# Attention, expert feed-forward, state-space scan and gated MLP per batch

A Trainium2 kernel in raw Bass, and a series of changes to it. Each change is traced through the code, then its result is given.

The kernel runs an attention block and an expert feed-forward block for a batch and leaves the result in xresB. A state-space stage then normalises xresB, scans it and stores the batch to x_ssm, and a later MLP phase reads it back. A prologue prepares batch 0, a hardware loop of B - 1 turns runs `attention(turn + 1)` and `feed_forward(turn + 1, x_read)` beside `ssm(turn, x_read)`, and a tail finishes the last batch. Every stage is a generator that asks for an engine with the events it needs; `interleave` picks the next request by time and rank, and each event is a semaphore count. Events that cross a turn go through `ended`, `carried` and `loop.before`.

## The inputs

The reference program's inputs, by name, type and shape:

~~~text
L0_attn_x: float32 [8, 512, 256]
L0_attn_ln_g: float32 [256]
L0_attn_ln_b: float32 [256]
L0_attn_W_hidden: float32 [256, 1024]
L0_attn_b_hidden: float32 [1024]
L0_attn_W_qk: float32 [256, 512]
L0_attn_b_qk: float32 [512]
L0_attn_os_gamma: float32 [2, 512]
L0_attn_os_beta: float32 [2, 512]
L0_attn_W_out: float32 [512, 256]
L0_attn_b_out: float32 [256]
L0_ffn_router_w: float32 [8, 256]
L0_ffn_router_bias: float32 [8]
L0_ffn_sw1: float32 [256, 512]
L0_ffn_sw3: float32 [256, 512]
L0_ffn_sw2: float32 [512, 256]
L0_ffn_ew1: float32 [8, 256, 256]
L0_ffn_ew2: float32 [8, 256, 256]
L0_c: float32 [8, 256]
L0_wmod: float32 [256, 1536]
L1_attn_W_in: float32 [256, 1024]
L1_attn_conv_w: float32 [4, 1, 512]
L1_attn_conv_b: float32 [512]
L1_attn_W_x: float32 [512, 96]
L1_attn_W_dt: float32 [64, 512]
L1_attn_b_dt: float32 [512]
L1_attn_A_log: float32 [512, 16]
L1_attn_D: float32 [512]
L1_attn_W_out: float32 [512, 256]
L1_ffn_w1_w: float32 [1024, 256]
L1_ffn_w1_s: float32 [1024]
L1_ffn_w2_w: float32 [1024, 256]
L1_ffn_w2_s: float32 [1024]
L1_ffn_h1_w: float32 [1024, 1024]
L1_ffn_h1_s: float32 [1024]
L1_ffn_h2_w: float32 [1024, 1024]
L1_ffn_h2_s: float32 [1024]
L1_ffn_w3_w: float32 [256, 1024]
L1_ffn_w3_s: float32 [256]
L1_c: float32 [8, 256]
L1_wmod: float32 [256, 1536]
~~~

## The kernel

This version passes the check below. Parts that the changes do not touch are left out, as marked.

~~~python
from contextlib import ExitStack
import concourse.bass as bass
from concourse import mybir
F32 = mybir.dt.float32
F32R = mybir.dt.float32r
U32 = mybir.dt.uint32
ALU = mybir.AluOpType
ACT = mybir.ActivationFunctionType
AX = mybir.AxisListType
P = 128
class Counts:
    def __init__(self):
        self.per_turn, self.last, self.kinds = {}, {}, []
class Event:
    def __init__(self, sem=None, value=None, at=0.0):
        self.sem, self.value, self.at = sem, value, at
    @property
    def pending(self):
        return self.sem is None
def filled(event, sem, value, at):
    event = event or Event()
    event.sem, event.value, event.at = sem, value, at
    return event
def copy_event(event, into):
    return filled(into, event.sem, event.value, event.at)
class Lane:
    def __init__(self, name, engine, sem, cost, loop):
        self.name, self.e, self.sem, self.cost, self.loop = name, engine, sem, cost, loop
        self.restart()
    def restart(self):
        self.count, self.seen, self.clock, self.table = 0, {}, 0.0, None
    def done(self, instruction, cost=None, into=None):
        instruction.then_inc(self.sem, 1)
        self.count += 1
        self.clock += self.cost if cost is None else cost
        return filled(into, self.sem, self.count, self.clock + SIGNAL_US)
    def wait(self, *events):
        for event in sorted((e for e in events if e is not None), key=lambda e: -e.value):
            if event.value <= self.seen.get(event.sem.name, NEVER):
# ... lines 40 to 43 left out
NEVER = -1 << 30
class Loop:
    def __init__(self):
        self.turn, self.counts = None, None
    def value(self, event):
        if self.turn is None:
            return event.value
        per_turn = self.counts.per_turn.get(event.sem.name, 0)
        return (self.turn + 1) * per_turn + event.value
    def before(self, key):
        if self.turn is None or self.counts is None:
            return []
        return [Event(e.sem, e.value - self.counts.per_turn.get(e.sem.name, 0))
                for e in self.counts.last.get(key, [])]
class Load:
    def __init__(self, sem):
        self.sem = sem
        self.restart()
    def restart(self):
        self.count = 0
    def start(self, lane, out, in_, into=None):
        lane.e.dma_start(out, in_).then_inc(self.sem, 16)
        self.count += 16
        return filled(into, self.sem, self.count, lane.clock + 3.0)
class Bank:
    def __init__(self, tensor):
        self.t, self.held, self.last_read = tensor, False, None
    @property
    def free(self):
        return self.last_read
    @free.setter
    def free(self, event):
        self.held, self.last_read = False, event
class Ring:
    def __init__(self, banks):
        self.banks = banks
    def best(self):
        left = [bank for bank in self.banks if not bank.held]
        return min(left, key=lambda bank: bank.free.at if bank.free else 0.0) if left else None
TABLE_US = 1.3
SAME_US = 0.1
SIGNAL_US = 0.13
def holds(lane, table):
    return table is None or lane.table == table or (table == ACT.Exp and lane.table == ACT.Ln)
class Request:
    def __init__(self, lane, events, table, ring, laid=()):
        self.lane, self.events, self.table, self.ring = lane, [e for e in events if e is not None], table, ring
        self.laid = [e for e in laid if e is not None]
    def answer(self):
        bank = self.ring.best() if self.ring is not None else None
        if bank is not None:
            bank.held = True
        return bank
# ... lines 97 to 107 left out
class Choice:
    def __init__(self, choices, events):
        self.requests = [(Request(lane, events, None, None), cost) for lane, cost, _ in choices]
        self.handicaps = [handicap for *_, handicap in choices]
    def start(self):
        if self.requests[0][0].start() is None:
            return None
        return self.best()[0].start()
    def best(self):
        return min(zip(self.requests, self.handicaps), key=lambda r: r[0][0].start() + r[0][1] + r[1])[0]
    def answer(self):
        request, cost = self.best()
        return request.lane, cost
def at(lane, *events, table=None, apart=False, ring=None, laid=()):
    bank = yield Request(lane, events, table, ring, laid)
    lane.wait(*events, bank and bank.free)
    if apart:
        lane.e.nop(nofuse=True)
    if not holds(lane, table):
        lane.clock += TABLE_US
        lane.table = table
    return bank
def either(choices, *events):
    lane, cost = yield Choice(choices, events)
    lane.wait(*events)
    return lane, cost
def start(*stages):
    yield stages
def chain(*stages):
    for stage in stages:
        yield from stage
def urgency(rank):
    yield rank
def interleave(*stages):
    heads = []
    def advance(stage, answer, place, rank):
        started = []
        while True:
            try:
                asked = stage.send(answer)
            except StopIteration:
                break
            if isinstance(asked, (Request, Choice)):
                heads.insert(place, (stage, asked, rank))
                place += 1
                break
            if isinstance(asked, int):
                rank, answer = asked, None
                continue
            started += asked
            answer = None
        for other in started:
            place = advance(other, None, place, rank)
        return place
    for stage in stages:
        advance(stage, None, len(heads), 1)
    while heads:
        ready = [(when // SAME_US, rank, when, n) for n, (_, asked, rank) in enumerate(heads) if (when := asked.start()) is not None]
        *_, n = min(ready)
        stage, asked, rank = heads.pop(n)
        advance(stage, asked.answer(), n, rank)
def adaln_kernel(nc, ins, out, counts):
    B, S, D = ins["L0_attn_x"].shape
    TT = S // P
    KD = D // P
    HID = ins["L0_attn_W_hidden"].shape[1] // 2
    KH = HID // P
    HS = ins["L0_ffn_sw1"].shape[1]
    KS = HS // P
    E, _, HR = ins["L0_ffn_ew1"].shape
    KR = HR // P
    INTER = ins["L1_attn_W_in"].shape[1] // 2
    KI = INTER // P
    NST = ins["L1_attn_A_log"].shape[1]
    DTR = ins["L1_attn_W_dt"].shape[0]
    KC = ins["L1_attn_conv_w"].shape[1]
    PAD = KC - 1
    DH = ins["w1_T"].shape[1]
    KF = DH // P
    HC = KI // 2
    EPS = 1e-5
    NMOD = 6
    SA, CA, GA, SB_, CB, GB = range(NMOD)
    FIRST, MIDDLE, LAST = range(3)
    PASS = 0.215
    def scratch(name, shape):
        return nc.dram_tensor(name, shape, F32, kind="Internal").ap()
# ... lines 195 to 197 left out
    def token_tiles(dram):
        return dram.rearrange("b (t p) d -> b p t d", p=P)
    def k_tiles(weights):
        return weights.rearrange("(k p) n -> p k n", p=P)
    def over_partitions(vector):
        return vector.partition_broadcast(P)
    x_in_v, x_ssm_v, out_v = map(token_tiles, (ins["L0_attn_x"], x_ssm, out))
    with ExitStack() as top:
        def sem(name):
            return top.enter_context(nc.semaphore(name))
        loop = Loop()
        PE = Lane("pe", nc.tensor, sem("pe_done"), 6 * PASS, loop)
        ACTE = Lane("act", nc.scalar, sem("act_done"), 0.55, loop)
        DVE = Lane("dve", nc.vector, sem("dve_done"), 0.68, loop)
        POOL = Lane("pool", nc.gpsimd, sem("pool_done"), 1.25, loop)
        SP = Lane("sp", nc.sync, sem("sp_done"), 0.1, loop)
        lanes = (PE, ACTE, DVE, POOL, SP)
        queues = {}
        def queue(kind):
            if kind not in queues:
                queues[kind] = Load(sem("dma_" + kind))
            return queues[kind]
        def dma(kind, out_, in_, into=None):
            return queue(kind).start(SP, out_, in_, into)
        banks = [Bank(top.enter_context(nc.psum_tensor(f"bank{i}", [P, 512], F32))) for i in range(8)]
        ended = {}
        def carried(key):
            return ended.get(key) or loop.before(key)
        def restart():
# ... lines 227 to 231 left out
        def all_sems():
            return [x.sem for x in (*lanes, *queues.values())]
        def join():
            for q in queues.values():
                if q.count:
                    SP.wait(Event(q.sem, q.count))
            nc.all_engine_barrier()
            for s in all_sems():
                nc.sync.sem_clear(s)
            nc.all_engine_barrier()
            restart()
        def turns(name, n, lay_out):
            known = counts.setdefault(name, Counts())
            for kind in known.kinds:
                queue(kind)
            join()
            for s in all_sems():
                if known.per_turn.get(s.name):
                    nc.sync.sem_inc(s, known.per_turn[s.name])
            nc.all_engine_barrier()
            with nc.Fori(0, n) as turn:
                loop.turn, loop.counts = turn, known
                for k, bank in enumerate(banks):
                    bank.free = (loop.before(f"bank{k}") or [None])[0]
                lay_out(turn)
                for k, bank in enumerate(banks):
                    if bank.free is not None:
                        ended[f"bank{k}"] = [bank.free]
            loop.turn = None
            known.per_turn = {x.sem.name: x.count for x in (*lanes, *queues.values())}
            known.last = dict(ended)
            known.kinds = [kind for kind, q in queues.items() if q.count]
            for q in queues.values():
                if q.count:
                    nc.sync.wait_ge(q.sem, (n + 1) * q.count)
            nc.all_engine_barrier()
            for s in all_sems():
                nc.sync.sem_clear(s)
            nc.all_engine_barrier()
            restart()
        def sb_in(stack):
            return lambda name, shape, dt=F32: stack.enter_context(nc.sbuf_tensor(name, shape, dt))
# ... lines 274 to 276 left out
        class Norm:
            def __init__(self, name, sb):
                self.stat6 = sb(f"{name}_stat6", [P, TT, 6])
                self.stat = sb(f"{name}_stat", [P, TT, 2])
                self.veps = sb(f"{name}_veps", [P, TT])
                self.rstd = sb(f"{name}_rstd", [P, TT])
        def layernorm(norm, x, xhat, x_ready, xhat_free=None):
            yield from at(DVE, x_ready)
            for t in range(TT):
                s6 = DVE.done(nc.vector.bn_stats(norm.stat6[:, t, :], x[:, t, :]), 0.33)
            yield from at(DVE, s6, apart=True)
            for t in range(TT):
                s2 = DVE.done(nc.vector.bn_aggr(norm.stat[:, t, :], norm.stat6[:, t, :]), 0.08)
            yield from at(DVE, s2)
            v = DVE.done(nc.vector.tensor_scalar(norm.veps[:, :], norm.stat[:, :, 1], EPS, None, ALU.add), 0.08)
            yield from at(POOL, v)
            r = POOL.done(nc.gpsimd.tensor_tensor(norm.rstd[:, :], norm.veps[:, :], minus_half[:, :], ALU.pow), 1.0)
            yield from at(DVE, r, xhat_free)
            for t in range(TT):
                done = DVE.done(nc.vector.tensor_scalar(xhat[:, t, :], x[:, t, :], norm.stat[:, t, 0:1],
                                                        norm.rstd[:, t:t + 1], ALU.subtract, ALU.mult), 0.4)
            return done
        def split(full, hi, lo, *ready, into=(None, None)):
            yield from at(DVE, *ready)
            h = DVE.done(nc.vector.tensor_copy(hi, full), 0.34, into=into[0])
            yield from at(DVE, h)
            return h, DVE.done(nc.vector.tensor_tensor(lo, full, hi.bitcast(F32), ALU.subtract), into=into[1])
        def modulated_T(ring, src, src_ready, scale, bias, full, hi, lo, *free):
            parts = [(Event(), Event(), Event()) for _ in range(KD)]
            def feature_tile(k):
                bank = yield from at(PE, src_ready, ring=ring)
                for t in range(TT):
                    i = nc.tensor.transpose(bank.t[:, t * P:(t + 1) * P], src[:, t, k * P:(k + 1) * P], ident[:, :])
                turned = PE.done(i, 1.2)
                yield from at(ACTE, turned, *free)
                m = ACTE.done(nc.scalar.activation(full[:, k, :], bank.t[:, :], ACT.Identity,
                                                   bias=bias(k), scale=scale(k)), into=parts[k][0])
                bank.free = m
                yield from split(full[:, k, :], hi[:, k, :], lo[:, k, :], m, *free, into=parts[k][1:])
            yield from start(*(feature_tile(k) for k in range(KD)))
            return parts
        def of_all(parts):
            return [event for part in parts for event in part]
        def split_product(out_, lhs, rhs, nk):
# ... lines 321 to 337 left out
        def pair_of(tile, pair):
            return tile[:, 2 * pair:2 * pair + 2, :]
        def bank_pair(bank):
            return bank.t[:, :].rearrange("p (t d) -> p t d", t=2)
# ... lines 342 to 351 left out
        def rounded(weights, places):
            free, events = [None] * len(places), []
            width = DH
            for name, dst in weights:
                tiles = width // dst.shape[2]
                for k in range(0, dst.shape[1], tiles):
                    n = len(events) % len(places)
                    place = places[n][:, :, :].rearrange("p a b -> p (a b)").rearrange("p (k n) -> p k n", k=tiles)
                    yield from at(SP, free[n])
                    got = dma(f"stage{n}", place, k_tiles(ins[name])[:, k:k + tiles, :])
                    lane, cost = yield from either([(ACTE, 1.1, 0.0), (DVE, 0.65, 0.0)], got)
                    part = dst[:, k:k + tiles, :]
                    free[n] = lane.done(nc.scalar.activation(part, place, ACT.Copy) if lane is ACTE
                                        else nc.vector.tensor_copy(part, place), cost)
                    events.append(free[n])
            return events
# ... lines 368 to 378 left out
        with ExitStack() as stack:
            sb = sb_in(stack)
            def rows_of(place, n):
                return place.rearrange("p (k n) -> p k n", k=n)
# ... lines 383 to 546 left out
            rt_small = sb("rt_small", [P, 4, TT])
            xresB = sb("xresB", [P, TT, D])
            hTH = sb("hTH", [P, KD, S], F32R)
            hTL = sb("hTL", [P, KD, S], F32R)
            gaB = sb("gaB", [P, D])
            colsB = sb("colsB", [P, NMOD * KD])
            RAW = KI * (PAD + S)
# ... lines 554 to 566 left out
            tokB = dt[:, 0:2, :].rearrange("p a (t d) -> p (a t) d", d=D)
            u = sb("u", [P, KI, S])
            xhatB = u[:, 0:2, :].rearrange("p a (t d) -> p (a t) d", d=D)
            hT = u[:, 2:4, :]
            bcb = sb("bcb", [P, 2, 2, S])
            ringA, ringB = Ring(banks[0:5]), Ring(banks[5:8])
            def w_cols(parts, k, c, w=P):
                return parts[0][:, k, c:c + w], parts[1][:, k, c:c + w]
            def rb(which):
                return rowsA[:, which:which + 1, :].broadcast_to([P, TT, D])
            def col(which, k):
                return colsA[:, which * KD + k:which * KD + k + 1]
            up_got, down_got = {}, {}
            def fetch(e, *free):
                yield from at(SP, *free)
                for kind, which, got, name in (("up", 0, up_got, "L0_ffn_ew1"), ("down", 1, down_got, "L0_ffn_ew2")):
                    dma(f"A_{kind}{e % 2}", w_e[:, e % 2, which, :].rearrange("p (k n) -> p k n", n=HR if which == 0 else D),
                        k_tiles(ins[name][e]), into=got[e])
            def attention(b):
                yield from at(SP, *carried("A.x2"))
                x_got = dma("A_x", xresA[:, :, :], x_in_v[b])
                rows_got = [dma("A_rows", rowsA[:, 0:3, :], mod_rows[0, b, 0:3].partition_broadcast(P)),
                            dma("A_gb", rowsA[:, 3:4, :], mod_rows[0, b, 5:6].partition_broadcast(P))]
                cols = dma("A_cols", colsA[:, :], mod_cols[0, b])
                yield from at(SP, x_got, *carried("A.experts"))
                os_got = [dma(f"A_os{j}", os_rows[:, j, :, :], ins["os_rows"][j].partition_broadcast(P)) for j in range(2)]
                n1 = yield from layernorm(normA, xresA, xhatA, x_got)
                yield from at(DVE, n1, *rows_got)
                m1 = DVE.done(nc.vector.tensor_tensor(h_tok[:, :, :], xhatA, rb(1), ALU.mult), 1.2)
                yield from at(DVE, m1)
                h_ready = DVE.done(nc.vector.tensor_tensor(h_tok[:, :, :], h_tok[:, :, :], rb(0), ALU.add), 1.2)
                n2 = yield from layernorm(normA, h_tok, xhatA, h_ready, m1)
                parts = yield from modulated_T(ringA, xhatA, n2, lambda k: lnc[:, 0, k:k + 1],
                                               lambda k: lnc[:, 1, k:k + 1], nT, nTH, nTL, *carried("A.experts"))
                qk_ready = [(Event(), Event()) for _ in range(TT)]
                scaled = [(Event(), Event()) for _ in range(TT)]
                def qk_tile(t):
                    bank = yield from at(PE, *of_all(parts), ring=ringA)
                    made = split_product(bank.t[:, :], lambda k: (nTH[:, k, t * P:(t + 1) * P], nTL[:, k, t * P:(t + 1) * P]),
                                         lambda k: w_cols(w_qk, k, 0, HID), KD)
                    tmp = tmpA[:, t % 2, :]
                    yield from at(DVE, made, *(scaled[t - 2] if t >= 2 else []))
                    biased = DVE.done(nc.vector.tensor_tensor(tmp, bank.t[:, :], bqk_row[:, :], ALU.add))
                    bank.free = biased
                    yield from at(ACTE, biased, table=ACT.Silu)
                    act = ACTE.done(nc.scalar.activation(tmp, tmp, ACT.Silu))
                    for which, lane, dst in ((0, DVE, q_tok), (1, POOL, k_tok)):
                        yield from start(scale_tile(t, act, which, lane, dst[:, t, :], tmp))
                def scale_tile(t, act, which, lane, dst, tmp):
                    yield from at(lane, act, *os_got)
                    m = lane.done(lane.e.tensor_tensor(dst, tmp, os_rows[:, which, 0, :], ALU.mult), into=scaled[t][which])
                    yield from at(lane, m)
                    lane.done(lane.e.tensor_tensor(dst, dst, os_rows[:, which, 1, :], ALU.add), into=qk_ready[t][which])
                yield from start(*(qk_tile(t) for t in range(TT)))
                for e in range(2):
                    up_got[e], down_got[e] = Event(), Event()
                    yield from fetch(e, *of_all(qk_ready))
                sims, exps = [Event() for _ in range(KH)], [Event() for _ in range(KH)]
                def sim_tile(d):
                    bank = yield from at(PE, *of_all(qk_ready), ring=ringA)
                    for t in range(TT):
                        i = nc.tensor.matmul(bank.t[:, :], q_tok[:, t, d * P:(d + 1) * P], k_tok[:, t, :],
# ... lines 629 to 638 left out
                def hidden_tile(d, half, dst):
                    bank = yield from at(PE, *of_all(parts), ring=ringA)
                    made = split_product(bank.t[:, :], lambda k: w_cols(w_hid, k, half * HID + d * P),
                                         lambda k: (nTH[:, k, :], nTL[:, k, :]), KD)
# ... lines 643 to 646 left out
                def hidden_tiles():
                    for d in range(KH):
                        for half, dst in ((0, v_T), (1, g_T)):
                            yield from hidden_tile(d, half, dst)
                yield from start(*(sim_tile(d) for d in range(KH)), hidden_tiles())
                yield from at(DVE, *exps)
                rc = DVE.done(nc.vector.reciprocal(rsum[:, :], esum[:, :]), 0.1)
                yield from at(DVE, rc)
                asum = DVE.done(nc.vector.tensor_tensor(attn_sum[:, :], esum[:, :], rsum[:, :], ALU.mult), 0.1)
                gated = []
                for d in range(KH):
                    yield from at(DVE, asum, *hidden[d])
                    gated.append(DVE.done(nc.vector.scalar_tensor_tensor(
                        out=v_T[:, d, :], in0=v_T[:, d, :], scalar=attn_sum[:, d:d + 1], in1=g_T[:, d, :],
                        op0=ALU.mult, op1=ALU.mult)))
                yield from at(POOL, n2)
                i1 = POOL.done(nc.gpsimd.tensor_tensor(h_tok[:, :, :], h_tok[:, :, :],
                                                       bout_row[:, None, :].broadcast_to([P, TT, D]), ALU.add), 2.4)
                made = [Event() for _ in range(TT // 2)]
                outs = yield from token_product(ringA, lambda k: v_T[:, k, :], lambda k: w_o[:, k, :], KH, D, *gated, made=made)
                wo_done = made[-1]
                for n, (bank, ev) in enumerate(zip(outs, made)):
                    hp, xp = pair_of(h_tok, n), pair_of(xresA, n)
                    yield from at(DVE, ev, i1)
                    i2 = DVE.done(nc.vector.tensor_tensor(hp, hp, bank_pair(bank), ALU.add))
                    bank.free = i2
                    yield from at(DVE, i2)
                    i3 = DVE.done(nc.vector.tensor_tensor(hp, hp, rowsA[:, 2:3, :].broadcast_to([P, 2, D]), ALU.mult))
                    yield from at(DVE, i3)
                    x1 = DVE.done(nc.vector.tensor_tensor(xp, xp, hp, ALU.add))
                ended["A.x1"] = [x1]
                ended["A.wo"] = [wo_done]
                ended["A.cols"] = [cols]
                ended["A.gb"] = rows_got[1:]
                ended["A.weights"] = [up_got[0], down_got[0], up_got[1], down_got[1]]
            def feed_forward(b, xresB_free=None):
                (x1,), (wo_done,), (cols,), (gb_got,) = (carried(f"A.{key}") or [None] for key in ("x1", "wo", "cols", "gb"))
                up_got[0], down_got[0], up_got[1], down_got[1] = carried("A.weights") or [None] * 4
                n3 = yield from layernorm(normA, xresA, xhatA, x1)
                yield from at(ACTE, cols)
                parts = yield from modulated_T(ringA, xhatA, n3, lambda k: col(CB, k), lambda k: col(SB_, k),
                                               nT, nTH, nTL, wo_done)
                rbank = yield from at(PE, *(part[0] for part in parts), ring=ringA)
                for t in range(TT):
                    for k in range(KD):
                        i = nc.tensor.matmul(rbank.t[:, t * E:(t + 1) * E], nT[:, k, t * P:(t + 1) * P], w_router[:, k, :],
                                             start=(k == 0), stop=(k == KD - 1))
                routed = PE.done(i, 0.8)
                scores_sig = rt[:, 0, :, :]
                yield from at(ACTE, routed, table=ACT.Sigmoid)
                sig = ACTE.done(nc.scalar.activation(
                    scores_sig, rbank.t[:, 0:TT * E].rearrange("p (t e) -> p t e", t=TT), ACT.Sigmoid), 0.2)
                rbank.free = sig
                def route():
                    sg, sel, oh1, oh2, msk, scored, comb, ix = (rt[:, j, :, :] for j in (0, 1, 3, 4, 5, 6, 7, 8))
                    small = 0.1
                    yield from at(DVE, sig)
                    a = DVE.done(nc.vector.tensor_tensor(sel, sg, rbias_row[:, None, :].broadcast_to([P, TT, E]), ALU.add), small)
                    yield from at(DVE, a, apart=True)
                    for t in range(TT):
# ... lines 707 to 716 left out
                    yield from at(DVE, a)
                    a = DVE.done(nc.vector.tensor_tensor(msk, oh1, oh2, ALU.add), small)
                    yield from at(DVE, a)
                    a = DVE.done(nc.vector.tensor_tensor(scored, msk, sg, ALU.mult), small)
                    yield from at(DVE, a)
                    den, ok, rden, half_ = (rt_small[:, j, :] for j in range(4))
                    a = DVE.done(nc.vector.tensor_reduce(den, scored, AX.X, ALU.add), small)
                    yield from at(DVE, a)
                    DVE.done(nc.vector.tensor_scalar(ok, den, 1e-9, None, ALU.is_gt), small)
                    DVE.done(nc.vector.tensor_scalar(half_, den, 1e-9, 0.5, ALU.is_le, ALU.mult), small)
                    a = DVE.done(nc.vector.tensor_scalar(den, den, 1e-9, None, ALU.add), small)
                    yield from at(DVE, a)
                    a = DVE.done(nc.vector.reciprocal(rden, den), small)
# ... lines 730 to 735 left out
                    yield from at(DVE, a)
                    DVE.done(nc.vector.tensor_tensor(comb, scored, msk, ALU.add), small, into=comb_ready)
                s_parts = [Event() for _ in range(KS)]
                def shared_tile(m):
# ... lines 740 to 753 left out
                def shared():
                    yield from start(*(shared_tile(m) for m in range(KS)))
                    made = [Event() for _ in range(TT // 2)]
                    outs = yield from token_product(ringA, lambda k: s_act[:, k, :], lambda k: w_s2[:, k, :], KS, D,
                                                    *s_parts, made=made)
                    for n, (bank, ev) in enumerate(zip(outs, made)):
                        yield from at(ACTE, ev, x1)
                        bank.free = ACTE.done(nc.scalar.activation(pair_of(h_tok, n), bank_pair(bank), ACT.Copy),
                                              into=summed[0][2 * n])
                        copy_event(summed[0][2 * n], summed[0][2 * n + 1])
                acts = [[Event() for _ in range(KR)] for _ in range(E)]
                downs = [[Event() for _ in range(TT // 2)] for _ in range(E)]
                def experts_up():
                    for e in range(E):
                        for m in range(KR):
                            bank = yield from at(PE, *(part[0] for part in parts), up_got[e], ring=ringA)
                            for k in range(KD):
                                c = k * HR + m * P
# ... lines 772 to 784 left out
                            yield from start(fetch(e + 2, downs[e][-1]))
                def weighted(e, outs):
                    for n, (bank, ev) in enumerate(zip(outs, downs[e])):
                        for j in range(2):
                            t = 2 * n + j
                            yield from at(DVE, ev, comb_ready, summed[e][t], summed[0][t])
                            DVE.done(nc.vector.scalar_tensor_tensor(
                                out=h_tok[:, t, :], in0=bank.t[:, j * D:(j + 1) * D], scalar=rt[:, 7, t, e:e + 1],
                                in1=h_tok[:, t, :], op0=ALU.mult, op1=ALU.add), 0.4, into=summed[e + 1][t])
                        bank.free = summed[e + 1][t]
                for e in range(2, E):
                    up_got[e], down_got[e] = Event(), Event()
                yield from start(shared(), route(), experts_up(), experts_down())
                yield from at(DVE, *summed[E])
                ended["A.experts"] = downs[-1]
                yield from at(DVE, gb_got)
                a = DVE.done(nc.vector.tensor_tensor(h_tok[:, :, :], h_tok[:, :, :], rb(3), ALU.mult), 1.2)
                yield from at(DVE, a, xresB_free)
                x2 = DVE.done(nc.vector.tensor_tensor(xresB[:, :, :], xresA[:, :, :], h_tok[:, :, :], ALU.add), 1.2)
                ended["A.x2"] = [x2]
            input_lanes = [(POOL, 2.35, 0.0), (DVE, 1.15, 0.0)]
            sum_lanes = [(POOL, 2.35, 0.0), (DVE, 1.15, 2.0)]
            def ssm(b, x_read):
                yield from urgency(FIRST)
                ga_got = dma("B_ga", gaB[:, :], mod_rows[1, b, GA].partition_broadcast(P))
                cols = dma("B_cols", colsB[:, :], mod_cols[1, b])
                def col(which, k):
                    return colsB[:, which * KD + k:which * KD + k + 1]
                y_last, out_read, stored_before = carried("B.y"), carried("B.out"), carried("B.stored")
                yield from at(POOL, *y_last, apart=True)
                pad_zero = POOL.done(nc.gpsimd.memset(raw[:, :, 0:PAD], 0.0), 0.1)
                yield from at(DVE, *y_last)
                n1 = yield from layernorm(normB, xresB, xhatB, *carried("A.x2") or [None])
                yield from at(ACTE, cols, *out_read, *y_last)
                parts = yield from modulated_T(ringB, xhatB, n1, lambda k: col(CA, k), lambda k: col(SA, k), hT, hTH, hTL)
                hs = [Event() for _ in range(KI)]
                gates = [Event() for _ in range(KI)]
                def conv_tile(c):
                    bank = yield from at(PE, *of_all(parts), ring=ringB)
                    made = split_product(bank.t[:, :], lambda k: w_cols(w_in, k, c * P),
                                         lambda k: (hTH[:, k, :], hTL[:, k, :]), KD)
                    yield from at(ACTE, made)
                    bank.free = rw = ACTE.done(nc.scalar.activation(raw[:, c, PAD:], bank.t[:, :], ACT.Copy))
                    o = cv[:, c % 2, :]
                    yield from at(DVE, rw, pad_zero, hs[c - 2] if c >= 2 else None)
                    a = DVE.done(nc.vector.tensor_scalar(o, raw[:, c, 0:S], conv_w[:, 0, c:c + 1], None, ALU.mult), 0.4)
                    for tap in range(1, KC):
                        yield from at(DVE, a)
                        a = DVE.done(nc.vector.scalar_tensor_tensor(
                            out=o, in0=raw[:, c, tap:tap + S], scalar=conv_w[:, tap, c:c + 1], in1=o,
                            op0=ALU.mult, op1=ALU.add))
                    yield from at(ACTE, a, table=ACT.Silu)
                    ACTE.done(nc.scalar.activation(hcv[:, c, :], cv[:, c % 2, :], ACT.Silu, bias=conv_b[:, c:c + 1]), into=hs[c])
                def gate_tile(c):
                    bank = yield from at(PE, *of_all(parts), ring=ringB)
                    made = split_product(bank.t[:, :], lambda k: w_cols(w_in, k, INTER + c * P),
                                         lambda k: (hTH[:, k, :], hTL[:, k, :]), KD)
                    yield from at(ACTE, made, table=ACT.Silu)
                    bank.free = ACTE.done(nc.scalar.activation(gate[:, c, :], bank.t[:, :], ACT.Silu), into=gates[c])
                yield from start(*(conv_tile(c) for c in range(KI)), chain(*(gate_tile(c) for c in range(KI))))
                ts_ready, bc_ready = Event(), Event()
                def dt_inputs():
# ... lines 847 to 902 left out
                exped, input_made, scanned, weighed, summed = ([Event() for _ in range(steps)] for _ in range(5))
                def of_step(events, step):
                    return events[step] if step >= 0 else None
                def spread(rows, which, readers):
                    for n in range(NST):
                        bank = yield from at(PE, bc_ready, ring=ringB)
# ... lines 909 to 911 left out
                        yield from at(ACTE, md, *(of_step(readers, (n - 2) * halves + h) for h in range(halves)))
                        bank.free = ACTE.done(nc.scalar.activation(bcb[:, n % 2, which, :], bank.t[:, :], ACT.Copy), into=rows[n])
                def decays():
                    for step in range(steps):
# ... lines 916 to 928 left out
                def scans():
                    for step in range(steps):
                        sv = st[:, step % 3, :, :]
                        yield from at(DVE, input_made[step], exped[step], zeroed)
                        DVE.done(nc.vector.tensor_tensor_scan(flat(sv), flat(dA[:, step % 2, :, :]), flat(sv), 0.0,
                                                              ALU.mult, ALU.add), 1.1, into=scanned[step])
                def weighings():
                    for step in range(steps):
# ... lines 937 to 940 left out
                def sums():
                    for step in range(steps):
                        half = step % halves
                        yv = y[:, half * HC:(half + 1) * HC, :]
                        lane, cost = yield from either(sum_lanes, weighed[step], of_step(summed, step - halves), y_ready)
                        lane.done(lane.e.tensor_tensor(yv, yv, st[:, step % 3, :, :], ALU.add), cost, into=summed[step])
                yield from start(spread(b_rows, 0, input_made), spread(c_rows, 1, weighed), decays(), scans(), weighings(),
                                 inputs(), sums())
                yield from at(DVE, *summed[-halves:], *gates)
                ended["B.y"] = summed[-halves:]
                yield from urgency(FIRST)
                for c in range(0, KI, 2):
                    yg = DVE.done(nc.vector.tensor_tensor(y[:, c:c + 2, :], y[:, c:c + 2, :], gate[:, c:c + 2, :], ALU.mult), 1.2)
                made = [Event() for _ in range(TT // 2)]
                outs = yield from token_product(ringB, lambda k: y[:, k, :], lambda k: w_out[:, k, :], KI, D, yg, made=made)
                ended["B.out"] = made[-1:]
                for n, (bank, ev) in enumerate(zip(outs, made)):
                    tp, xp = pair_of(tokB, n), pair_of(xresB, n)
                    yield from at(DVE, ev, ga_got)
                    a = DVE.done(nc.vector.tensor_tensor(tp, bank_pair(bank), gaB[:, None, :].broadcast_to([P, 2, D]), ALU.mult))
                    bank.free = a
                    yield from at(DVE, a)
                    a = DVE.done(nc.vector.tensor_tensor(tp, tp, xp, ALU.add), into=x_read if n else None)
                yield from at(SP, a)
                ended["B.stored"] = [dma("B_store", x_ssm_v[b], tokB)]
            interleave(chain(attention(0), feed_forward(0)))
            def layer0_and_ssm(turn):
                x_read = Event()
                interleave(chain(attention(turn + 1), feed_forward(turn + 1, x_read)), ssm(turn, x_read))
            turns("layer0_and_ssm", B - 1, layer0_and_ssm)
            def first_mlp_weights():
                yield from urgency(LAST + 1)
                for j, name in enumerate(("w1_s", "w2_s", "h1_s", "h2_s")):
                    dma("w", sc_in[:, j, :], ins[f"L1_ffn_{name}"])
                dma("w", s3_row[:, :], over_partitions(ins["L1_ffn_w3_s"]))
                yield from rounded((("w1_T", w1), ("h1_T", h1), ("w3_T", w3)), [nT, rowsA, tmpA])
            interleave(ssm(B - 1, Event()), first_mlp_weights())
            join()
        with ExitStack() as stack:
            sb = sb_in(stack)
            w2 = sb("w2", [P, KD, DH], F32R)
            h2 = sb("h2", [P, KF, DH], F32R)
            xres = [sb(f"xresM{i}", [P, TT, D]) for i in range(2)]
            gbM = [sb(f"gbM{i}", [P, D]) for i in range(2)]
            xhat = sb("xhatM", [P, TT, D])
            hTM = sb("hTM", [P, KD, S])
            hTH = sb("hTHM", [P, KD, S], F32R)
            hTL = sb("hTLM", [P, KD, S], F32R)
            colsM = sb("colsM", [P, NMOD * KD])
            normM = Norm("normM", sb)
            silu_w1 = sb("silu_w1", [P, 2, S])
            up_full = sb("up_full", [P, 2, S])
            mid_full = sb("mid_full", [P, 2, S])
            f_H = [sb(f"f_H{i}", [P, KF, S], F32R) for i in range(2)]
            f_L = [sb(f"f_L{i}", [P, KF, S], F32R) for i in range(2)]
# ... lines 996 to 1006 left out
            def two_before(tiles, m, before):
                return (tiles if m >= 2 else before)[m - 2]
            def mlp_up(b, slot, stored, front_before, halves_before, up_before, f_read, front, got, halves, up_read, w2_got):
                yield from at(SP, stored)
                x_got = dma(f"M_x{slot}", xres[slot][:, :, :], x_ssm_v[b])
                dma(f"M_gb{slot}", gbM[slot][:, :], mod_rows[1, b, GB].partition_broadcast(P), into=got)
                yield from at(SP, *front_before)
                cols = dma("M_cols", colsM[:, :], mod_cols[1, b])
                def col(which, k):
                    return colsM[:, which * KD + k:which * KD + k + 1]
                yield from at(DVE, *front_before, up_before)
                n1 = yield from layernorm(normM, xres[slot], xhat, x_got)
                yield from at(ACTE, cols, *front_before)
                parts = yield from modulated_T(ring_up, xhat, n1, lambda k: col(CB, k), lambda k: col(SB_, k),
                                               hTM, hTH, hTL)
                yield from at(PE, *of_all(parts))
                for part, event in zip(of_all(parts), front):
                    copy_event(part, event)
                for m in range(KF):
                    bank = yield from at(PE, ring=ring_up)
                    md = ternary(bank, w1, m, hTH, hTL, KD, parts)
                    yield from at(ACTE, md, *two_before(halves, m, halves_before), table=ACT.Silu)
                    a1 = ACTE.done(nc.scalar.activation(silu_w1[:, m % 2, :], bank.t[:, :], ACT.Silu, scale=sc_in[:, 0, m:m + 1]))
                    bank.free = a1
                    bank = yield from at(PE, *w2_got, ring=ring_up)
                    md = ternary(bank, w2, m, hTH, hTL, KD, parts, into=up_read if m == KF - 1 else None)
                    yield from start(gate_and_split(m, bank, md, a1, f_read, halves, halves_before))
            def gate_and_split(m, bank, md, a1, f_read, halves, halves_before):
# ... lines 1035 to 1085 left out
            def mlp(downs, ups, *beside, w2_got=()):
                state = {key: [carried("M." + key) or [None] * size] for key, size in LEFT.items()}
                def new(*keys):
                    for key in keys:
                        state[key].append([Event() for _ in range(LEFT[key])])
                def now(key):
                    return state[key][-1]
                def before(key):
                    return state[key][-2]
                stages = []
# ... lines 1096 to 1110 left out
            LEFT = {"front": 3 * KD, "halves": 2 * KF, "got": 1, "up_read": 1, "h1_read": 1, "h2_read": 1,
                    "lasts": 2 * KF, "summed": KF, "stored": 1}
            def pairs(events):
                return list(zip(events[::2], events[1::2]))
            w2_got = [Event() for _ in range(KD)]
# ... lines 1116 to 1126 left out
TURNED = {"router_T": "L0_ffn_router_w", "w1_T": "L1_ffn_w1_w", "w2_T": "L1_ffn_w2_w",
          "h1_T": "L1_ffn_h1_w", "h2_T": "L1_ffn_h2_w", "w3_T": "L1_ffn_w3_w"}
PER_FEATURE = ["L0_attn_ln_g", "L0_attn_ln_b", "L0_attn_b_hidden", "L1_attn_conv_w", "L1_attn_conv_b",
               "L1_attn_b_dt", "L1_attn_D", "L1_ffn_w1_s", "L1_ffn_w2_s", "L1_ffn_h1_s", "L1_ffn_h2_s"]
def kernel(**inputs):
# ... lines 1132 to 1147 left out
    def program(counts):
        nc = bacc.Bacc("TRN2", target_bir_lowering=False, num_devices=1)
        aps = {name: nc.dram_tensor(name, a.shape, mybir.dt.from_np(a.dtype), kind="ExternalInput").ap()
               for name, a in arrays.items()}
        out = nc.dram_tensor("x_out", inputs["L0_attn_x"].shape, F32, kind="ExternalOutput").ap()
# ... lines 1153 to 1160 left out
~~~

## The check

Each version is built for the chip and then run in the instruction-level simulator with its race detector on. The run must end, and the outputs must be finite and agree with the reference within bounds. A version can fail by a data race (a PSUM bank conflict among them), a semaphore race, a deadlock, NaN or inf, wrong values, a read of memory that it has not written, or a refusal by the build. The simulator fills memory that was never written with NaN and refuses most reads of bytes that still belong to an earlier tile.

## Change 1, to the kernel above

~~~diff
--- before.py
+++ after.py
@@ -676,7 +676,6 @@
                     x1 = DVE.done(nc.vector.tensor_tensor(xp, xp, hp, ALU.add))
                 ended["A.x1"] = [x1]
                 ended["A.wo"] = [wo_done]
-                ended["A.cols"] = [cols]
                 ended["A.gb"] = rows_got[1:]
                 ended["A.weights"] = [up_got[0], down_got[0], up_got[1], down_got[1]]
             def feed_forward(b, xresB_free=None):
@@ -974,7 +973,9 @@
                     dma("w", sc_in[:, j, :], ins[f"L1_ffn_{name}"])
                 dma("w", s3_row[:, :], over_partitions(ins["L1_ffn_w3_s"]))
                 yield from rounded((("w1_T", w1), ("h1_T", h1), ("w3_T", w3)), [nT, rowsA, tmpA])
-            interleave(ssm(B - 1, Event()), first_mlp_weights())
+            x_read = Event()
+            interleave(chain(attention(B - 1), feed_forward(B - 1, x_read), first_mlp_weights()),
+                       chain(ssm(B - 2, x_read), ssm(B - 1, Event())))
             join()
         with ExitStack() as stack:
             sb = sb_in(stack)
~~~

The change stops attention from recording cols under ended["A.cols"], and replaces the tail's single ssm(B - 1) with attention(B - 1) and feed_forward(B - 1) ahead of first_mlp_weights, beside ssm(B - 2) and ssm(B - 1). Two things are to be checked: whether feed_forward's activations read colsA only after the A_cols load has landed, and whether xresB holds batch B - 2 when the tail's ssm(B - 2) reads it.

SP issues `A_cols` and later, behind a wait on `x_got`, the two `A_os` loads; each fills a 128-partition tile, so each uses 16 DMA engines. The Trainium skill's page "DMA: Bandwidth & Descriptors" states that an engine's semaphore increment lands after every earlier write of that engine. DVE waits for `os_got` in `scale_tile`, and ACTE follows through `n3` and the transposes, so colsA has landed though `cols` is now None.

`turns("layer0_and_ssm", B - 1, layer0_and_ssm)` is unchanged, so xresB leaves the loop holding batch B - 1, and the tail's `ssm(B - 2, x_read)` works on the wrong batch. Values are compared only after the run.

The final add of `ssm(B - 2, x_read)` fills `x_read`, which releases that stage's store and feed_forward's write alike. The ssm chain ranks FIRST, 0 against 1, and goes first: `ssm(B - 1, Event())` finds no event of the unissued write in `carried("A.x2")`, so its `bn_stats` read xresB at once. The write then waits for `a` and `xresB_free` only. Both run on DVE, but no semaphore wait orders the write behind those reads: a data race on xresB.

Verdict: it fails with a data race.

Result: the version failed with a data race.

~~~text
RaceCondition: Single-core race (core 0)
WRITE(xresB) without proper synchronization with prior op READ(xresB) which is DVE instruction #2357, but this WRITE is only synchronized with DVE instructions through #2356.
Prior Instruction I-5493 : DVE BNStats out=[dt.float32@normB_stat6_set:[[24, 128], [1, 6]]] in=[dt.float32@xresB_set:[[1024, 128], [1, 256]]]  update:S[dve_done]++1
Current Instruction I-5498 : DVE TensorTensor wait:S[dve_done]>=270 out=[dt.float32@xresB_set:[[1024, 128], [1, 1024]]] in=[dt.float32@xresA_set:[[1024, 128], [1, 1024]], dt.float32@h_tok_set:[[1024, 128], [1, 1024]]] op=AluOpType.add  update:S[dve_done]++1
~~~

## Change 2, to the kernel above

~~~diff
--- before.py
+++ after.py
@@ -582,7 +582,7 @@
                 for kind, which, got, name in (("up", 0, up_got, "L0_ffn_ew1"), ("down", 1, down_got, "L0_ffn_ew2")):
                     dma(f"A_{kind}{e % 2}", w_e[:, e % 2, which, :].rearrange("p (k n) -> p k n", n=HR if which == 0 else D),
                         k_tiles(ins[name][e]), into=got[e])
-            def attention(b):
+            def attention_input(b):
                 yield from at(SP, *carried("A.x2"))
                 x_got = dma("A_x", xresA[:, :, :], x_in_v[b])
                 rows_got = [dma("A_rows", rowsA[:, 0:3, :], mod_rows[0, b, 0:3].partition_broadcast(P)),
@@ -598,6 +598,12 @@
                 n2 = yield from layernorm(normA, h_tok, xhatA, h_ready, m1)
                 parts = yield from modulated_T(ringA, xhatA, n2, lambda k: lnc[:, 0, k:k + 1],
                                                lambda k: lnc[:, 1, k:k + 1], nT, nTH, nTL, *carried("A.experts"))
+                left = dict(parts=of_all(parts), os=os_got, n2=[n2], rows=rows_got, cols=[cols])
+                ended.update({"A." + key: events for key, events in left.items()})
+            def attention(b):
+                (n2,), os_got, rows_got, (cols,) = (carried("A." + key) or [None] * n for key, n in (
+                    ("n2", 1), ("os", 2), ("rows", 2), ("cols", 1)))
+                parts = [carried("A.parts")]
                 qk_ready = [(Event(), Event()) for _ in range(TT)]
                 scaled = [(Event(), Event()) for _ in range(TT)]
                 def qk_tile(t):
@@ -667,7 +673,7 @@
                 wo_done = made[-1]
                 for n, (bank, ev) in enumerate(zip(outs, made)):
                     hp, xp = pair_of(h_tok, n), pair_of(xresA, n)
-                    yield from at(DVE, ev, i1)
+                    yield from at(DVE, ev, i1, rows_got[0])
                     i2 = DVE.done(nc.vector.tensor_tensor(hp, hp, bank_pair(bank), ALU.add))
                     bank.free = i2
                     yield from at(DVE, i2)
@@ -676,10 +682,9 @@
                     x1 = DVE.done(nc.vector.tensor_tensor(xp, xp, hp, ALU.add))
                 ended["A.x1"] = [x1]
                 ended["A.wo"] = [wo_done]
-                ended["A.cols"] = [cols]
                 ended["A.gb"] = rows_got[1:]
                 ended["A.weights"] = [up_got[0], down_got[0], up_got[1], down_got[1]]
-            def feed_forward(b, xresB_free=None):
+            def feed_forward(b, xresB_free=None, x2=None):
                 (x1,), (wo_done,), (cols,), (gb_got,) = (carried(f"A.{key}") or [None] for key in ("x1", "wo", "cols", "gb"))
                 up_got[0], down_got[0], up_got[1], down_got[1] = carried("A.weights") or [None] * 4
                 n3 = yield from layernorm(normA, xresA, xhatA, x1)
@@ -800,11 +805,11 @@
                 yield from at(DVE, gb_got)
                 a = DVE.done(nc.vector.tensor_tensor(h_tok[:, :, :], h_tok[:, :, :], rb(3), ALU.mult), 1.2)
                 yield from at(DVE, a, xresB_free)
-                x2 = DVE.done(nc.vector.tensor_tensor(xresB[:, :, :], xresA[:, :, :], h_tok[:, :, :], ALU.add), 1.2)
+                x2 = DVE.done(nc.vector.tensor_tensor(xresB[:, :, :], xresA[:, :, :], h_tok[:, :, :], ALU.add), 1.2, into=x2)
                 ended["A.x2"] = [x2]
             input_lanes = [(POOL, 2.35, 0.0), (DVE, 1.15, 0.0)]
             sum_lanes = [(POOL, 2.35, 0.0), (DVE, 1.15, 2.0)]
-            def ssm(b, x_read):
+            def ssm(b, x_read, x2=None):
                 yield from urgency(FIRST)
                 ga_got = dma("B_ga", gaB[:, :], mod_rows[1, b, GA].partition_broadcast(P))
                 cols = dma("B_cols", colsB[:, :], mod_cols[1, b])
@@ -814,7 +819,7 @@
                 yield from at(POOL, *y_last, apart=True)
                 pad_zero = POOL.done(nc.gpsimd.memset(raw[:, :, 0:PAD], 0.0), 0.1)
                 yield from at(DVE, *y_last)
-                n1 = yield from layernorm(normB, xresB, xhatB, *carried("A.x2") or [None])
+                n1 = yield from layernorm(normB, xresB, xhatB, x2 or (carried("A.x2") or [None])[0])
                 yield from at(ACTE, cols, *out_read, *y_last)
                 parts = yield from modulated_T(ringB, xhatB, n1, lambda k: col(CA, k), lambda k: col(SA, k), hT, hTH, hTL)
                 hs = [Event() for _ in range(KI)]
@@ -963,18 +968,22 @@
                     a = DVE.done(nc.vector.tensor_tensor(tp, tp, xp, ALU.add), into=x_read if n else None)
                 yield from at(SP, a)
                 ended["B.stored"] = [dma("B_store", x_ssm_v[b], tokB)]
-            interleave(chain(attention(0), feed_forward(0)))
+            interleave(chain(attention_input(0), attention(0), feed_forward(0), attention_input(1)))
             def layer0_and_ssm(turn):
                 x_read = Event()
-                interleave(chain(attention(turn + 1), feed_forward(turn + 1, x_read)), ssm(turn, x_read))
-            turns("layer0_and_ssm", B - 1, layer0_and_ssm)
+                interleave(chain(attention(turn + 1), feed_forward(turn + 1, x_read), attention_input(turn + 2)),
+                           ssm(turn, x_read))
+            turns("layer0_and_ssm", B - 2, layer0_and_ssm)
             def first_mlp_weights():
                 yield from urgency(LAST + 1)
+                yield from at(SP, *carried("A.x2"))
                 for j, name in enumerate(("w1_s", "w2_s", "h1_s", "h2_s")):
                     dma("w", sc_in[:, j, :], ins[f"L1_ffn_{name}"])
                 dma("w", s3_row[:, :], over_partitions(ins["L1_ffn_w3_s"]))
                 yield from rounded((("w1_T", w1), ("h1_T", h1), ("w3_T", w3)), [nT, rowsA, tmpA])
-            interleave(ssm(B - 1, Event()), first_mlp_weights())
+            x_read, x2 = Event(), Event()
+            interleave(chain(attention(B - 1), feed_forward(B - 1, x_read, x2), first_mlp_weights()),
+                       chain(ssm(B - 2, x_read), ssm(B - 1, Event(), x2)))
             join()
         with ExitStack() as stack:
             sb = sb_in(stack)
~~~

The change splits attention_input out of attention, runs it one batch ahead, shortens the loop to B - 2 turns, and finishes the last two batches in the tail with an x2 event. Two things are to be checked: whether the events attention_input leaves in ended order attention's reads across the turn edge, and whether the tail's ssm(B - 1) reads xresB only after feed_forward(B - 1) has written it.

`attention_input` puts its events in `ended`, and `known.last = dict(ended)` keeps them. `loop.before` takes one `per_turn` off each value and `Loop.value` adds `(turn + 1) * per_turn`, so attention waits for turn * per_turn + value. The `sem_inc` ahead of the loop supplies one `per_turn`, so the previous turn's instruction brings its semaphore to exactly that count. In turn 0 the increment alone satisfies it, and `join()` has finished `attention_input(1)`. PE waits on the parts, POOL on `n2`, DVE on `os_got` and `rows_got[0]`: the reads are ordered.

With B - 2 turns the last `feed_forward(turn + 1, x_read)` leaves batch B - 2 in xresB, which the tail's `ssm(B - 2, x_read)` needs. `feed_forward(B - 1, x_read, x2)` overwrites it only after `x_read`, filled by that stage's last residual add, and `into=x2` fills the shared event. `ssm(B - 1, Event(), x2)` hands `x2` to layernorm, since an Event object counts as true, so DVE waits for the write's count before its first `bn_stats`. `ssm(B - 2, x_read)` has no `x2`, so no circle forms.

Verdict: it passes the check.

Result: the version passed the check.

## Change 3, on top of change 2

~~~diff
--- before.py
+++ after.py
@@ -673,7 +673,7 @@
                 wo_done = made[-1]
                 for n, (bank, ev) in enumerate(zip(outs, made)):
                     hp, xp = pair_of(h_tok, n), pair_of(xresA, n)
-                    yield from at(DVE, ev, i1, rows_got[0])
+                    yield from at(DVE, ev, i1)
                     i2 = DVE.done(nc.vector.tensor_tensor(hp, hp, bank_pair(bank), ALU.add))
                     bank.free = i2
                     yield from at(DVE, i2)
~~~

The change removes rows_got[0] from the events that DVE waits for before attention adds each output bank into h_tok. Two things are to be checked: whether DVE's multiply by rowsA[:, 2:3, :] is still ordered after the A_rows load in every loop turn, and whether the same read in the tail's attention(B - 1) is ordered after the load that the last turn started.

`attention_input` issues the `A_rows` load, which covers rows 0 to 2, and then asks `at(DVE, n1, *rows_got)` ahead of `m1`. DVE thus waits for the load's full 16 in the turn that starts it. The Trainium skill's page "PSUM — Partial Sum Buffer" says that VectorE's queue is strict FIFO, so the multiply by `rowsA[:, 2:3, :]` in the next turn's attention stands behind that wait. For turn 0 the prologue's `attention_input(1)` made the same wait. The next load into rowsA waits on SP for `carried("A.x2")`, which DVE signals after the multiply, so the rows stay put.

The load for batch B - 1 is started by `attention_input(turn + 2)` in turn B - 3, and DVE waits for it in that turn. After the loop SP also waits for `(n + 1) * q.count`. With n = B - 2 and 16 per turn that is 16 * (B - 1), exactly the 16 of `sem_inc` plus B - 2 loads. An all-engine barrier follows before the tail's `attention(B - 1)`, so this read is ordered too.

Verdict: it passes the check.

Result: the version passed the check.

## Change 4, to the kernel above

~~~diff
--- before.py
+++ after.py
@@ -676,10 +676,9 @@
                     x1 = DVE.done(nc.vector.tensor_tensor(xp, xp, hp, ALU.add))
                 ended["A.x1"] = [x1]
                 ended["A.wo"] = [wo_done]
-                ended["A.cols"] = [cols]
                 ended["A.gb"] = rows_got[1:]
                 ended["A.weights"] = [up_got[0], down_got[0], up_got[1], down_got[1]]
-            def feed_forward(b, xresB_free=None):
+            def feed_forward(b, xresB_free=None, x2=None):
                 (x1,), (wo_done,), (cols,), (gb_got,) = (carried(f"A.{key}") or [None] for key in ("x1", "wo", "cols", "gb"))
                 up_got[0], down_got[0], up_got[1], down_got[1] = carried("A.weights") or [None] * 4
                 n3 = yield from layernorm(normA, xresA, xhatA, x1)
~~~

The change removes the assignment of ended["A.cols"] at the end of attention and adds a parameter x2 with default None to feed_forward. Two things are to be checked: whether ended["A.x2"] still records the event of the write to xresB, and whether feed_forward's activations on ACTE read colsA only after the A_cols load of that batch has landed.

`x2 = DVE.done(` assigns the name inside feed_forward, so the new parameter is overwritten before `ended["A.x2"] = [x2]` stores it. `done` gets no `into`, so `filled` makes a fresh Event with DVE's count for the write to xresB. Both calls, `feed_forward(0)` and `feed_forward(turn + 1, x_read)`, pass no third argument. The record stands.

With the assignment gone, `carried(f"A.{key}") or [None]` gives None for cols, and `at(ACTE, cols)` waits for nothing. SP issues `A_cols`, then waits for `x_got`, then issues the two `A_os` loads. Each fills a 128-partition tile and so uses all 16 DMA engines. The Trainium skill's page "DMA: Bandwidth & Descriptors" states that an engine's semaphore increment lands only after every earlier write from that engine. A full `A_os` count therefore covers colsA.

`scale_tile` makes DVE wait for `os_got`, and attention passes `fetch` only once every `qk_ready` event is filled, so that wait stands ahead of `n3` on DVE. PE's transposes wait for `n3`, and ACTE waits for `turned` before each activation that reads colsA. The read is ordered.

Verdict: it passes the check.

Result: the version passed the check.
